# A change to a kernel

A Trainium2 kernel in raw Bass. Each change is traced through the code before it is run; then its result is given, and at the end why.

## The inputs

The reference program's inputs, by name, type and shape:

~~~text
x: float32 [3125, 32]
src: int32 [100000]
dst: int32 [100000]
edge_attr_16: float32 [100000, 16]
L0_gnn_kernel: float32 [16, 1024]
L0_gnn_bias: float32 [1024]
L1_gnn_W1: float32 [48, 48]
L1_gnn_b1: float32 [48]
L1_gnn_W2: float32 [32, 48]
L1_gnn_b2: float32 [32]
~~~

## The kernel

This version passes the check below. Parts that the changes do not touch are left out, as marked.

~~~python
from contextlib import ExitStack
import concourse.bass as bass
import numpy as np
from concourse import mybir
F32 = mybir.dt.float32
F32R = mybir.dt.float32r
BF16 = mybir.dt.bfloat16
I16 = mybir.dt.int16
U8 = mybir.dt.uint8
I32 = mybir.dt.int32
ALU = mybir.AluOpType
ACT = mybir.ActivationFunctionType
AX = mybir.AxisListType
EDGE_TILE = 125
GROUP_TILES = 4
GROUP = EDGE_TILE * GROUP_TILES
SUPER_GROUPS = 2
SUPER = GROUP * SUPER_GROUPS
NODE_TILE = 128
BANK = 512
# ... lines 21 to 28 left out
CLOSE_CHUNKS = 2
CLOSE_PARTS = 96
CLOSE_ROWS = CLOSE_CHUNKS * CLOSE_PARTS
# ... lines 32 to 48 left out
def gnn_program(nc, x_nodes, src_rows, dst_rows, src_cols, dst_cols, bond_rows, w1_node, consts, shapes,
                node_row, x_tiles, node_kernel, span_starts, out):
    N, D = out.shape
    E = src_rows.shape[0]
    BOND = bond_rows.shape[0]
    HID = w1_node.shape[1]
    TILES = E // EDGE_TILE
    GROUPS = E // GROUP
    SUPERS = E // SUPER
# ... lines 58 to 65 left out
    CHUNKS = BOND * D // 128
# ... lines 67 to 76 left out
    def sem(name):
        return top.enter_context(nc.semaphore(name))
# ... lines 79 to 103 left out
    spread_close_sb = sb(top, "spread_close_sb", [128, CLOSE_CHUNKS, 128], F32R)
# ... lines 105 to 111 left out
    kernel_cols, bias_sb, w2_sb, b2_sb, sum_quarters_sb, sum_parts_cols, identity_sb, close_node, node_id, b1_cols = columns(
        consts_sb, [CHUNKS * D, D, D, D, 2 * D, D + 1, 128, CLOSE_CHUNKS, HALF_TILES, 1])
# ... lines 114 to 123 left out
    with ExitStack() as ctx:
# ... lines 125 to 139 left out
        bank = sb(ctx, "bank", [PREP, PER], F32)
# ... lines 141 to 165 left out
        spread_bond_cols, spread_x_f, spread_close_cols, w_node_f, w_edge_f = columns(shapes_sb, [CHUNKS * 128, 128, CLOSE_CHUNKS * 128, HID, HID])
        spread_bond_f = spread_bond_cols.rearrange("p (c n) -> p c n", c=CHUNKS)
        spread_close_f = spread_close_cols.rearrange("p (c n) -> p c n", c=CLOSE_CHUNKS)
# ... lines 169 to 192 left out
        with nc.Block() as block:
# ... lines 194 to 247 left out
            def _(act):
                act.dma_start(node_kernel_sb[:, :], node_kernel).then_inc(kernel_loaded, 16)
                act.dma_start(x_tiles_sb[:, :, :], x_tiles).then_inc(kernel_loaded, 16)
                for h in range(NODE_TILES):
                    act.wait_ge(edge_made, h + 1)
                    nc.scalar.activation(edge_rows[:, h, :].rearrange("p (a r) -> p a r", a=2), edge_ps[:, h % EDGE_PS, :, 0:ROW * D // 2],
                                         ACT.Copy).then_inc(edge_copied, 1)
# ... lines 255 to 259 left out
                nc.scalar.activation(halves[:, :, 1, :], half_f[:, :, :], ACT.Copy).then_inc(halves_ready, 1)
# ... lines 261 to 263 left out
                for to, of in ((spread_close_sb[:, :, :], spread_close_f[:, :, :]), (spread_bond_sb[:, :, :], spread_bond_f[:, :, :]), (spread_x_sb[:, :], spread_x_f[:, :]),
                               (w1_node_parts[:, 0, 0:HID], w_node_f[:, :]), (w_edge_high[:, :], w_edge_f[:, :])):
                    nc.scalar.activation(to, of, ACT.Copy).then_inc(consts_high, 1)
# ... lines 267 to 323 left out
    messages = sb(top, "messages", [EDGE_TILE, TILES, D], F32)
    def far_parts(ctx, name, index, bond, bond_whole, turned, turned_ps, send_ps, spread_ps, index_loaded, bond_loaded, bond_stored, bond_cleared,
                  bond_high, bond_split, slot_free, turned_done, turned_copied, send_done, send_copied, store_bonds, load_bonds, store_last_bonds, bond_low):
# ... lines 327 to 335 left out
        gather_ps = spread_ps[:, 0:SUPER_GROUPS, :]
        bond_ps = spread_ps[:, SUPER_GROUPS:SUPER_GROUPS + CHUNKS, :]
# ... lines 338 to 351 left out
        SUPER_TILES = SUPER_GROUPS * GROUP_TILES
# ... lines 353 to 362 left out
        def sync_part(sp):
            def body(s, slot):
# ... lines 365 to 370 left out
                sp.dma_start(index[:, slot, :], row_table[ROWS_DST:ROWS_DST + 1, bass.ds(start, SUPER)].partition_broadcast(128)).then_inc(index_loaded[slot], 16)
# ... lines 372 to 379 left out
                for half in range(HALVES):
                    sp.dma_start(mask[half * 64:half * 64 + 64, slot, :],
                                 half_table[0, half:half + 1, bass.ds(start, SUPER)].partition_broadcast(64)).then_inc(mask_loaded[slot], 16)
            paired_loop(sp, SUPERS, body)
            store_last_bonds(sp)
            sp.wait_ge(nodes_loaded, 32)
        def vector_part(dve):
# ... lines 387 to 412 left out
            paired_loop(dve, SUPERS, body)
            groups(SUPERS - 1, 1)
        def scalar_part(act):
            H = HALF_TILES
            def evacuate(s, slot):
                act.wait_ge(pick_used, s * H + H)
                wait(act, gather_ready, s * SUPER_GROUPS)
                for k in range(SUPER_GROUPS):
                    nc.scalar.activation(raw[:, k * GROUP:(k + 1) * GROUP], gather_ps[:, k, 0:GROUP], ACT.Copy).then_inc(raw_ready, 1)
            def copy_turned(s, slot):
                act.wait_ge(turned_done, s * TURNS + TURNS)
                nc.scalar.activation(turned[:, slot, :, :], by_group(turned_ps), ACT.Copy).then_inc(turned_copied, 1)
            def copy_sent(s):
                act.wait_ge(send_done, s + 1)
                nc.scalar.activation(messages[:, bass.ds(s * SUPER_TILES, SUPER_TILES), :],
                                     send_ps[:, 0:SUPER_TILES * D].rearrange("p (t d) -> p t d", d=D), ACT.Copy).then_inc(send_copied, 1)
            def bond_parts(s, slot):
# ... lines 430 to 432 left out
                nc.scalar.activation(bond[:, slot, :], bond_whole[:, slot, :], ACT.Copy).then_inc(bond_high, 1)
            def finish(s, slot, more=None):
# ... lines 435 to 440 left out
                if not first_use(s):
                    copy_sent(s - 1)
# ... lines 443 to 448 left out
            def copy_x(i, k, s):
# ... lines 450 to 452 left out
                nc.scalar.activation(x_sb[:, k, :], gather_ps[:, k, 0:GROUP], ACT.Copy).then_inc(x_copied, 1)
            paired_loop(act, SUPERS, body)
            finish(SUPERS - 1, 1)
            copy_turned(SUPERS - 1, 1)
            copy_sent(SUPERS - 1)
        def tensor_part(pe):
# ... lines 459 to 472 left out
            def turn(left, right, start, stop):
                for t in range(GROUP_TILES):
                    last = nc.tensor.matmul(by_group(turned_ps)[t * D:(t + 1) * D, :, :], left, right[:, :, t * EDGE_TILE:(t + 1) * EDGE_TILE],
# ... lines 476 to 485 left out
            def send(s, slot):
                pe.wait_ge(turned_copied, s + 1)
                wait(pe, send_copied, s)
                for k in range(SUPER_GROUPS):
                    last = nc.tensor.transpose(send_ps[:, k * 128:(k + 1) * 128], turned[:, slot, k, :], identity_sb[:, :])
                last.then_inc(send_done, 1)
# ... lines 492 to 512 left out
            paired_loop(pe, SUPERS, body)
            turn_outer(SUPERS - 1, 0)
            turn_outer(SUPERS - 1, 1)
            send(SUPERS - 1, 1)
        def pool_part(pool):
# ... lines 518 to 540 left out
            paired_loop(pool, SUPERS, body)
            finish(SUPERS - 1, 1, SUPERS)
        return sync_part, vector_part, scalar_part, tensor_part, pool_part
    def message_stage():
# ... lines 545 to 547 left out
        turned_ps = pb(ctx, name("turned_ps"), [128, BANK])
        send_ps = pb(ctx, name("send_ps"), [128, BANK])
        spread_ps = pb(ctx, name("spread_ps"), [128, SUPER_GROUPS + CHUNKS, BANK])
# ... lines 551 to 560 left out
        send_done = sem(name("send_done"))
        send_copied = sem(name("send_copied"))
        SUPER_TILES = SUPER_GROUPS * GROUP_TILES
        def store_bonds(sp, s, slot, start):
# ... lines 565 to 567 left out
            sp.dma_start(bond_parts_dram[:, bass.ds(start, SUPER)], bond[at:at + SPLIT * BOND, slot, :].bitcast(F32)).then_inc(bond_stored[slot], 16)
        def load_bonds(sp, slot, start):
            for at in BONDS_AT[:SPLIT]:
                sp.dma_start(bond_whole[at:at + BOND, slot, :], bond_rows[:, bass.ds(start, SUPER)]).then_inc(bond_loaded[slot], 16)
        def store_last_bonds(sp):
            for slot in range(2):
                store_bonds(sp, SUPERS + slot, slot, (SUPERS - 2 + slot) * SUPER)
            for slot in range(2):
                sp.wait_ge(bond_stored[slot], 16 * (SUPERS // 2))
        def bond_low(slot):
            low = bond[64:128, slot, :]
            nc.gpsimd.tensor_tensor(low, bond_whole[64:128, slot, :], low, ALU.subtract).then_inc(bond_split, 1)
        far_ctx = ExitStack()
        index = sb(far_ctx, name("index"), [128, 2, SUPER], I16)
        bond = sb(far_ctx, name("bond"), [128, 2, SUPER], F32R)
        bond_whole = sb(far_ctx, name("bond_whole"), [128, 2, SUPER], F32)
        far = far_parts(far_ctx, name, index, bond, bond_whole, turned, turned_ps, send_ps[0:EDGE_TILE, :], spread_ps, index_loaded, bond_loaded, bond_stored, bond_cleared,
                        bond_high, bond_split, slot_free, turned_done, turned_copied, send_done, send_copied, store_bonds, load_bonds, store_last_bonds, bond_low)
        far_ctx.close()
        CHUNK_SUPERS = 4
        CHUNK = CHUNK_SUPERS * SUPER
        BOND_CHUNKS = (SUPERS - EARLY_SUPERS) // CHUNK_SUPERS
        table_rows = sb(ctx, name("table_rows"), [128, TABLE_SLOTS, PIECES, CLOSE_CHUNKS, D], F32)
        product = sb(ctx, name("product"), [128, 2, CLOSE_CHUNKS, SUPER], F32)
        near = sb(ctx, name("near"), [CLOSE_PARTS, TABLE_SLOTS, SUPER], U8)
        PAIR_SLOTS = TABLE_SLOTS // 2
        bonds = sb(ctx, name("bonds"), [128, PAIR_SLOTS, 2, SUPER], F32R)
        chunk_whole = sb(ctx, name("chunk_whole"), [128, CHUNK // BOND_SEGMENTS], F32)
        chunk_high = sb(ctx, name("chunk_high"), [128, CHUNK // BOND_SEGMENTS], F32R)
        chunk_low = sb(ctx, name("chunk_low"), [128, CHUNK // BOND_SEGMENTS], F32R)
        table_loaded = [sem(name(f"table_loaded{i}")) for i in range(TABLE_SLOTS)]
        ones_set = sem(name("ones_set"))
        product_cleared = sem(name("product_cleared"))
        table_cleared = sem(name("table_cleared"))
        spread_done = sem(name("spread_done"))
        product_done = sem(name("product_done"))
        chunk_loaded = sem(name("chunk_loaded"))
        high_done = sem(name("high_done"))
        low_done = sem(name("low_done"))
        chunk_stored = sem(name("chunk_stored"))
        chunk_ready = sem(name("chunk_ready"))
        chunk_free = sem(name("chunk_free"))
        def fourfold_loop(engine, body, first=1, last=1):
            rounds = SUPERS // TABLE_SLOTS
            for s in range(first * TABLE_SLOTS):
                body(s, s % TABLE_SLOTS)
            with engine.Fori(first, rounds - last) as r:
                for slot in range(TABLE_SLOTS):
                    body(r * TABLE_SLOTS + slot, slot)
            for s in range((rounds - last) * TABLE_SLOTS, SUPERS):
                body(s, s % TABLE_SLOTS)
        def rounds(s, slot):
            return s // TABLE_SLOTS + 1 if isinstance(s, int) else (s - slot) // TABLE_SLOTS + 1
        def early(s, n):
            return isinstance(s, int) and s < n
        SYNC_PIECES, SCALAR_PIECES = range(PIECES // 2), range(PIECES // 2, PIECES)
        def load_rows(engine, queue, s, slot, pieces):
            _, first_rows = nc.values_load_multi_w_load_instructions(
                piece_first[0:1, bass.ds(s * PIECES + pieces.start, len(pieces))], engines=[queue], min_val=0, max_val=(N - 1) * ROW,
                skip_runtime_bounds_check_because="a dst is below N")
            for w, row in zip(pieces, first_rows):
                engine.dma_start(table_rows[0:CLOSE_PARTS, slot, w, :, :], edge_table[bass.ds(row, CLOSE_ROWS), :].rearrange("(p c) d -> p c d", c=CLOSE_CHUNKS)
                                 ).then_inc(table_loaded[slot], 16)
        def sync_close(sp):
            def edges(s, pair):
                start = s * SUPER if isinstance(s, int) else sp.snap(s * SUPER)
                if not early(s, EARLY_SUPERS) and pair == 0:
                    sp.wait_ge(chunk_stored, s * (32 // CHUNK_SUPERS) - 32 * (EARLY_SUPERS // CHUNK_SUPERS - 1))
                    sp.sem_inc(slot_free, 1)
                if first_use(s):
                    sp.wait_ge(ones_set, 1)
                if not early(s, TABLE_SLOTS):
                    sp.wait_ge(spread_done, s * CLOSE_CHUNKS - (TABLE_SLOTS - 2) * CLOSE_CHUNKS)
                    sp.sem_inc(slot_free, 1)
                sp.dma_start(bonds[0:SPLIT * BOND, pair, :, :].rearrange("b s e -> b (s e)").bitcast(F32), bond_parts_dram[:, bass.ds(start, 2 * SUPER)]).then_inc(bond_loaded[pair], 16)
            def numbers(s, pair):
                start = s * SUPER if isinstance(s, int) else sp.snap(s * SUPER)
                if not early(s, TABLE_SLOTS):
                    sp.wait_ge(product_done, s * CLOSE_CHUNKS - (TABLE_SLOTS - 2) * CLOSE_CHUNKS)
                    sp.sem_inc(slot_free, 1)
                sp.dma_start(near[:, pair * 2:pair * 2 + 2, :], near_table[0:1, bass.ds(start, 2 * SUPER)].partition_broadcast(CLOSE_PARTS)
                             ).then_inc(index_loaded[pair], 16)
            def body(s, slot):
                if slot % 2 == 0:
                    edges(s, slot // 2)
                if not early(s, TABLE_SLOTS):
                    sp.wait_ge(turned_done, s * CLOSE_CHUNKS - (TABLE_SLOTS - 1) * CLOSE_CHUNKS)
                    sp.sem_inc(slot_free, 1)
                load_rows(sp, mybir.EngineType.SP, s, slot, SYNC_PIECES)
                if slot % 2 == 0:
# ... lines 658 to 666 stand in the diff
                    dve.wait_ge(spread_done, s * CLOSE_CHUNKS + c + 1)
                    by_group = lambda a: a.rearrange("p (k e) -> p k e", e=GROUP)
# ... lines 669 to 691 stand in the diff
                    load_rows(act, mybir.EngineType.Activation, s - 1 + TABLE_SLOTS, (slot - 1) % TABLE_SLOTS, SCALAR_PIECES)
# ... lines 693 to 701 stand in the diff
                    last = nc.tensor.matmul(spread_ps[:, SUPER_GROUPS * c + k, 0:GROUP], spread_close_sb[:, c, :],
                                            bonds[:, slot // 2, slot % 2, k * GROUP:(k + 1) * GROUP], start=True, stop=True)
                last.then_inc(spread_done, 1)
            def turn(s, slot, c):
                to = turn_bank(slot)[:, 0:SUPER_GROUPS * EDGE_TILE]
                for j in range(2):
                    for w in range(GROUP_TILES):
                        q = w * 2 + j
                        last = nc.tensor.matmul(to[w * D:(w + 1) * D, j * PIECE:(j + 1) * PIECE], table_rows[:, slot, q, c, :],
                                                product[:, slot % 2, c, q * PIECE:(q + 1) * PIECE],
                                                start=c == 0 and j == 0, stop=c == CLOSE_CHUNKS - 1, skip_group_check=True)
                last.then_inc(turned_done, 1)
            def send(s, slot):
                pe.wait_ge(turned_copied, s + 1)
                for j in range(2):
                    last = nc.tensor.transpose(send_bank(slot)[0:EDGE_TILE, j * 128:(j + 1) * 128], turned[:, slot % 2, j, :], identity_sb[:, :])
                last.then_inc(send_done, 1)
            def body(s, slot):
                pe.wait_ge(bond_loaded[slot // 2], rounds(s, slot) * 16)
                for c in range(CLOSE_CHUNKS):
                    if not early(s, 1):
                        pe.wait_ge(product_done, s * CLOSE_CHUNKS - CLOSE_CHUNKS + c + 1)
                    spread(s, slot, c)
                    if c == 1 and not early(s, 2):
                        send(s - 2, slot)
                    if not early(s, 1):
                        before = (slot - 1) % TABLE_SLOTS
                        if c == 0 and first_use(s - 1):
                            pe.wait_ge(product_cleared, 1)
                            pe.wait_ge(table_cleared, 1)
                        if c == 0:
                            pe.wait_ge(table_loaded[before], rounds(s - 1, before) * 16 * PIECES)
                        turn(s - 1, before, c)
            pe.wait_ge(ones_set, 1)
            fourfold_loop(pe, body)
            send(SUPERS - 2, 0)
            last_slot = (SUPERS - 1) % TABLE_SLOTS
            pe.wait_ge(table_loaded[last_slot], rounds(SUPERS - 1, last_slot) * 16 * PIECES)
            for c in range(CLOSE_CHUNKS):
                pe.wait_ge(product_done, (SUPERS - 1) * CLOSE_CHUNKS + c + 1)
                turn(SUPERS - 1, last_slot, c)
            send(SUPERS - 1, 1)
        def pool_close(pool):
            by_segment = lambda a: a.rearrange("b (s c) -> s b c", s=BOND_SEGMENTS)
            def load(i):
                start = EARLY_SUPERS * SUPER + i * CHUNK
                pool.dma_start(chunk_whole[:, :], by_segment(bond_rows[:, bass.ds(start, CHUNK)])).then_inc(chunk_loaded, 16)
            def split(i, more):
                start = EARLY_SUPERS * SUPER + i * CHUNK
                pool.wait_ge(chunk_loaded, i * 16 + 16)
                wait(pool, chunk_stored, i * 32)
                pool.sem_inc(chunk_free, 1)
                nc.gpsimd.tensor_copy(chunk_high[:, :], chunk_whole[:, :]).then_inc(high_done, 1)
                pool.wait_ge(high_done, i + 1)
                nc.gpsimd.tensor_tensor(chunk_low[:, :], chunk_whole[:, :], chunk_high[:, :], ALU.subtract).then_inc(low_done, 1)
                pool.wait_ge(low_done, i + 1)
                pool.sem_inc(chunk_ready, 1)
                if more:
                    load(i + 1)
                for part, of in ((bond_parts_dram[0:BOND, :], chunk_high), (bond_parts_dram[BOND:, :], chunk_low)):
                    pool.dma_start(by_segment(part[:, bass.ds(start, CHUNK)]), of[:, :].bitcast(F32)).then_inc(chunk_stored, 16)
            load(0)
            nc.gpsimd.memset(table_rows[CLOSE_PARTS:128, :, :, :, :], 0.0).then_inc(table_cleared, 1)
            pool.wait_ge(table_cleared, 1)
            split(0, True)
            with pool.Fori(1, BOND_CHUNKS - 1) as i:
                split(i, True)
            split(BOND_CHUNKS - 1, False)
            pool.wait_ge(chunk_stored, 32 * BOND_CHUNKS)
        far_sync, far_vector, far_scalar, far_tensor, far_pool = far
        def pool_far(pool):
            nc.gpsimd.memset(bond_whole[:, :, :], 0.0).then_inc(bond_cleared, 1)
            far_pool(pool)
        def close_or_far(engine, close_part, far_part):
            flag = engine.value_load(is_close[0:1, 0:1], min_val=0, max_val=1)
            with engine.If(flag > 0):
                close_part(engine)
            with engine.Else():
                far_part(engine)
        with ctx, nc.Block() as block:
            @block.sync
            def _(sp):
                close_or_far(sp, sync_close, far_sync)
            @block.gpsimd
            def _(pool):
                close_or_far(pool, pool_close, pool_far)
            @block.vector
            def _(dve):
                close_or_far(dve, vector_close, far_vector)
            @block.scalar
            def _(act):
                close_or_far(act, scalar_close, far_scalar)
            @block.tensor
            def _(pe):
                close_or_far(pe, tensor_close, far_tensor)
    def normalize(dve, step, part, at, value, square, stat, root, variance_done, root_done):
        v = nc.vector
# ... lines 799 to 810 left out
    def source_stage():
# ... lines 812 to 844 left out
        with inner, nc.Block() as block:
            @block.scalar
            def _(act):
                def high(s, slot):
                    wait(act, masked_done, s - 1)
                    nc.scalar.activation(parts[:, slot % 2, :, 0:D], messages[:, bass.ds(s * BATCH, BATCH), :], ACT.Copy).then_inc(high_done, 1)
                def distance(s, n):
                    t = ACT_TILES[n]
                    wait(act, place_used, s * BATCH - BATCH + t + 1)
                    nc.scalar.activation(place[:, t, :], node_iota[:, 0:QUARTER_NODES], ACT.Abs, bias=src_quarter_col[:, bass.ds(s * BATCH + t, 1)],
# ... lines 855 to 871 left out
            def _(dve):
                def low(s, slot):
                    dve.wait_ge(high_done, s + 1)
                    nc.vector.tensor_tensor(parts[:, slot % 2, :, D:2 * D], messages[:, bass.ds(s * BATCH, BATCH), :], parts[:, slot % 2, :, 0:D],
                                            ALU.subtract).then_inc(low_done, 1)
                def mask(s, slot):
# ... lines 878 to 880 left out
                    nc.vector.tensor_tensor(masked[:, slot % SLOTS, :, :, :], parts[:, slot % 2, :, :].unsqueeze(2).to_broadcast(shape),
                                            quarter_mask[:, bass.ds(s * BATCH, BATCH), :].unsqueeze(3).to_broadcast(shape), ALU.mult).then_inc(masked_done, 1)
                def put(s, n):
                    t = VECTOR_TILES[n]
                    wait(dve, place_used, s * BATCH - BATCH + t + 1)
                    nc.vector.tensor_scalar(place[:, t, :], node_iota[:, 0:QUARTER_NODES], src_quarter_col[:, bass.ds(s * BATCH + t, 1)],
# ... lines 887 to 963 left out
        with ctx, nc.Block() as block:
            @block.scalar
            def _(act):
                nc.scalar.activation(by_half(sums[:, 0, :]), sums_ps[:, 0, :, 0:HALF_QUARTER], ACT.Copy).then_inc(sums_copied, 1)
                def copy_nodes(b):
                    act.wait_ge(nodes_turned, b + 1)
                    at = slice(b * BANK_TURNS, min((b + 1) * BANK_TURNS, TURNS))
                    nc.scalar.activation(nodes_sb[:, at, :], node_ps[:, b, 0:(at.stop - at.start) * NODE_TILE].rearrange("p (g n) -> p g n", n=NODE_TILE),
                                         ACT.Copy).then_inc(nodes_copied, 1)
# ... lines 973 to 978 left out
                for b, at in hidden_banks:
# ... lines 980 to 982 left out
                    nc.scalar.activation(hidden_sb[:, at, :], hidden_ps(b, at.stop - at.start), ACT.Copy).then_inc(hidden_copied, 1)
# ... lines 984 to 1042 left out
    def hidden_stage():
        ctx = ExitStack()
        name = lambda n: f"{n}_m1"
        PAIRS = SUPERS // 2
# ... lines 1047 to 1049 left out
        SUPER_TILES = SUPER_GROUPS * GROUP_TILES
        FIRST_LOOKED_UP = PAIRS * SUPER_TILES
# ... lines 1052 to 1057 left out
        node_rows = sb(ctx, name("node_rows"), [EDGE_TILE, 2, SUPER_TILES, HID], F32)
# ... lines 1059 to 1062 left out
        turned_ps = pb(ctx, name("turned_ps"), [128, BANK])
        send_ps = pb(ctx, name("send_ps"), [EDGE_TILE, BANK])
# ... lines 1065 to 1082 left out
        send_done = sem(name("send_done"))
        send_copied = sem(name("send_copied"))
# ... lines 1085 to 1103 left out
        with ctx, nc.Block() as block:
            @block.sync
            def _(sp):
                def body(s, slot):
# ... lines 1108 to 1113 left out
                    sp.dma_start(index[:, slot, :], row_table[ROWS_SRC:ROWS_SRC + 1, bass.ds(start, SUPER)].partition_broadcast(128)).then_inc(index_loaded[slot], 16)
# ... lines 1115 to 1118 left out
                    for at, of in BOND_COPIES:
                        sp.dma_start(bond[at:at + of.shape[0], LOOKED_UP, slot, :].bitcast(F32), of[:, bass.ds(second, SUPER)]).then_inc(bond_loaded[LOOKED_UP][slot], 16)
                    wait(sp, gather_ready, s - 1)
                    sp.sem_inc(slot_free, 1)
                    for half in range(HALVES):
                        sp.dma_start(mask[half * 64:half * 64 + 64, slot, :],
                                     half_table[1, half:half + 1, bass.ds(start, SUPER)].partition_broadcast(64)).then_inc(mask_loaded[slot], 16)
                    wait(sp, hidden_done, (in_turn(PICKED, s - 2) + 1) * SUPER_GROUPS)
                    sp.sem_inc(slot_free, 1)
                    for at, of in BOND_COPIES:
                        sp.dma_start(bond[at:at + of.shape[0], PICKED, slot, :].bitcast(F32), of[:, bass.ds(start, SUPER)]).then_inc(bond_loaded[PICKED][slot], 16)
# ... lines 1130 to 1132 left out
            def _(pool):
                pool.wait_ge(src_loaded, 16)
                for s in range(PAIRS):
                    slot = s % 2
                    wait(pool, hidden_done, (in_turn(LOOKED_UP, s - 2) + 1) * SUPER_GROUPS)
                    for t in range(SUPER_TILES):
                        at = s * SUPER_TILES + t
                        pool.indirect_dma_start(node_rows[:, slot, t, :], None, hidden_table,
                                                bass.IndirectOffsetOnAxis(src_id[:, at:at + 1], 0)).then_inc(rows_landed[slot], 16)
# ... lines 1142 to 1162 left out
            def _(act):
# ... lines 1164 to 1176 left out
                def copy_turned(kind, s):
                    act.wait_ge(turned_done, in_turn(kind, s) + 1)
                    nc.scalar.activation(turned[:, 1 - kind, :, :], by_group(turned_ps), ACT.Copy).then_inc(turned_copied, 1)
                def copy_sent(kind, s):
                    act.wait_ge(send_done, in_turn(kind, s) + 1)
                    tile = s * SUPER_TILES + (FIRST_LOOKED_UP if kind == LOOKED_UP else 0)
                    nc.scalar.activation(messages[:, bass.ds(tile, SUPER_TILES), :],
                                         send_ps[:, 0:SUPER_TILES * D].rearrange("p (t d) -> p t d", d=D), ACT.Copy).then_inc(send_copied, 1)
                def body(s, slot):
# ... lines 1186 to 1189 left out
                    if not first_use(s):
                        relu(PICKED, s - 1, 0)
                        relu(PICKED, s - 1, 1)
                        copy_sent(LOOKED_UP, s - 1)
# ... lines 1194 to 1199 left out
                    if not first_use(s):
                        copy_sent(PICKED, s - 1)
# ... lines 1202 to 1206 left out
                copy_sent(LOOKED_UP, PAIRS - 1)
                copy_turned(PICKED, PAIRS - 1)
                copy_sent(PICKED, PAIRS - 1)
            @block.tensor
            def _(pe):
                def turn(kind, s):
                    pe.wait_ge(relu_done, (in_turn(kind, s) + 1) * SUPER_GROUPS)
                    wait(pe, turned_copied, in_turn(kind, s))
                    for t in range(GROUP_TILES):
                        last = nc.tensor.matmul(by_group(turned_ps)[t * D:(t + 1) * D, :, :], w2_sb[:, :], hidden[:, :, t * EDGE_TILE:(t + 1) * EDGE_TILE],
                                                start=True, stop=True, skip_group_check=True)
                    last.then_inc(turned_done, 1)
                def send(kind, s):
                    pe.wait_ge(turned_copied, in_turn(kind, s) + 1)
                    wait(pe, send_copied, in_turn(kind, s))
                    for k in range(SUPER_GROUPS):
                        last = nc.tensor.transpose(send_ps[:, k * 128:(k + 1) * 128], turned[:, 1 - kind, k, :], identity_sb[:, :])
                    last.then_inc(send_done, 1)
# ... lines 1225 to 1236 left out
                def hide_looked_up(s, slot, k):
                    hide_bond(LOOKED_UP, s, slot, k)
                    pe.wait_ge(rows_landed[slot], times(s, slot) * 16 * SUPER_TILES)
# ... lines 1240 to 1274 left out
    def target_stage():
# ... lines 1276 to 1302 left out
        def vector_part(dve, near):
# ... lines 1304 to 1307 left out
            def rest_parts(s, slot):
                dve.wait_ge(high_done, s + 1)
                nc.vector.tensor_tensor(rest[:, slot, :, :], messages[:, bass.ds(s * BATCH, BATCH), :], parts[:, slot, :, 0:D],
# ... lines 1311 to 1319 left out
            def body_far(s, slot):
                rest_parts(s, slot)
                low_parts(s, slot)
                for t in range(BATCH):
                    q = s * BATCH + t
                    wait(dve, parts_free, q + 1 - RING)
                    nc.vector.tensor_scalar(place[:, t % RING, :], node_iota[:, :], dst_col[:, bass.ds(q, 1)], None, ALU.is_equal).then_inc(place_ready, 1)
# ... lines 1327 to 1331 left out
        def tensor_part(pe, near):
# ... lines 1333 to 1336 left out
            def body(s, slot):
                if near:
                    _, column = nc.values_load_multi_w_load_instructions(
                        first[0:1, bass.ds(s * BATCH_GROUPS, BATCH_GROUPS)], engines=[mybir.EngineType.PE], min_val=0,
# ... lines 1341 to 1344 left out
                for t in range(BATCH):
                    if near:
                        at = [(bass.ds(column[t // GROUP_TILES], WINDOW_NODES), near_place[:, slot, :, t, :])]
# ... lines 1348 to 1361 left out
        with inner, nc.Block() as block:
# ... lines 1363 to 1366 left out
            def _(act):
                def body(s, slot):
                    wait(act, place_ready, s - 1)
                    nc.scalar.activation(dst_near[:, slot, :, :], dst_near_col[:, bass.ds(s * BATCH, BATCH)].unsqueeze(2).to_broadcast([EDGE_TILE, BATCH, RUN]),
                                         ACT.Copy).then_inc(dst_ready, 1)
                    wait(act, parts_free, s * BATCH - BATCH)
                    nc.scalar.activation(parts[:, slot, :, 0:D], messages[:, bass.ds(s * BATCH, BATCH), :], ACT.Copy).then_inc(high_done, 1)
                    act.wait_ge(rest_done, s + 1)
                    nc.scalar.activation(parts[:, slot, :, D:2 * D], rest[:, slot, :, :], ACT.Copy).then_inc(middle_done, 1)
# ... lines 1376 to 1401 left out
        with ctx, nc.Block() as block:
            @block.scalar
            def _(act):
                for b in range(0, ACC_BANKS, 2):
                    n = SPAN if b < ACC_BANKS - 1 else NODES - b * SPAN
                    nc.scalar.activation(sums[:, b * SPAN:b * SPAN + n], sums_ps[:, b * BANK:b * BANK + n], ACT.Copy).then_inc(sums_copied, 1)
# ... lines 1408 to 1457 left out
def laid_out(x, src, dst, edge_attr_16, L0_gnn_kernel, L0_gnn_bias, L1_gnn_W1, L1_gnn_b1, L1_gnn_W2, L1_gnn_b2):
    a = {k: np.asarray(v) for k, v in locals().items()}
    x, src, dst, bond = a["x"], a["src"], a["dst"], a["edge_attr_16"]
    D, E, BOND = x.shape[1], src.shape[0], bond.shape[1]
# ... lines 1462 to 1467 left out
    close_row = np.arange(128)[:, None] * CLOSE_CHUNKS + np.arange(CLOSE_CHUNKS)[None, :]
# ... lines 1469 to 1513 left out
~~~

## The check

Each version is built for the chip and then run in the instruction-level simulator with its race detector on. The run must end, and the outputs must be finite and agree with the reference within bounds. A version can fail by a data race, a semaphore race, a deadlock, NaN or inf, wrong values, a read of memory that it has not written, or a refusal by the build. The simulator fills memory that was never written with NaN and refuses most reads of bytes that still belong to an earlier tile. The race detector takes semaphore waits and drains, with what follows from them, as order. Queue order serves between TensorE's matmuls and transposes, except in the row-tile case below; on another engine it does not order a compute instruction's write after an earlier compute instruction's read, whatever the distance. It also counts as data races, when nothing orders them, two engines on one PSUM bank and 32-partition quadrant, reads included; two matmuls from different row tiles of one tiling mode into one bank and quadrant; and two Pool instructions in which different Q7 cores both read or both write the same 16 partitions, the cores being counted from each operand's start partition. A wait on an engine's compute instruction covers its earlier compute instructions. Most reads of SBUF or PSUM bytes last written under another tensor's name are refused, padding included.

## Change 1, to the kernel above

~~~diff
--- before.py
+++ after.py
@@ -658,9 +658,17 @@
                     numbers(s, slot // 2)
             fourfold_loop(sp, body, first=EARLY_SUPERS // TABLE_SLOTS)
             sp.wait_ge(nodes_loaded, 32)
+        def turn_bank(slot):
+            return (turned_ps, send_ps)[slot % 2]
+        def send_bank(slot):
+            return spread_ps[:, SUPER_GROUPS * CLOSE_CHUNKS + slot % 2, :]
         def vector_close(dve):
             nc.vector.memset(bonds[:, :, :, :].bitcast(F32), 1.0).then_inc(ones_set, 1)
             nc.vector.memset(product[CLOSE_PARTS:128, :, :, :], 0.0).then_inc(product_cleared, 1)
+            def copy_sent(s, slot):
+                dve.wait_ge(send_done, s + 1)
+                nc.vector.tensor_copy(messages[:, bass.ds(s * SUPER_TILES, SUPER_TILES), :].rearrange("p (w j) d -> p j w d", j=2),
+                                      send_bank(slot)[0:EDGE_TILE, 0:SUPER_TILES * D].rearrange("p (j w d) -> p j w d", j=2, d=D)).then_inc(send_copied, 1)
             def body(s, slot):
                 dve.wait_ge(index_loaded[slot // 2], rounds(s, slot) * 16)
                 for c in range(CLOSE_CHUNKS):
@@ -669,23 +677,17 @@
                     nc.vector.scalar_tensor_tensor(out=by_group(product[0:CLOSE_PARTS, slot % 2, c, :]), in0=by_group(near[:, slot, :]), scalar=close_node[0:CLOSE_PARTS, c:c + 1],
                                                    in1=spread_ps[0:CLOSE_PARTS, SUPER_GROUPS * c:SUPER_GROUPS * (c + 1), 0:GROUP],
                                                    op0=ALU.is_equal, op1=ALU.mult).then_inc(product_done, 1)
+                if not early(s, 2):
+                    copy_sent(s - 2, slot)
             fourfold_loop(dve, body)
-        def turn_bank(slot):
-            return (turned_ps, send_ps)[slot % 2]
-        def send_bank(slot):
-            return spread_ps[:, SUPER_GROUPS * CLOSE_CHUNKS + slot % 2, :]
+            copy_sent(SUPERS - 2, 0)
+            copy_sent(SUPERS - 1, 1)
         def scalar_close(act):
             def copy_turned(s, slot):
                 act.wait_ge(turned_done, s * CLOSE_CHUNKS + CLOSE_CHUNKS)
                 nc.scalar.activation(turned[:, slot % 2, :, :], turn_bank(slot)[:, 0:SUPER_GROUPS * EDGE_TILE].rearrange("p (j e) -> p j e", e=EDGE_TILE),
                                      ACT.Copy).then_inc(turned_copied, 1)
-            def copy_sent(s, slot):
-                act.wait_ge(send_done, s + 1)
-                nc.scalar.activation(messages[:, bass.ds(s * SUPER_TILES, SUPER_TILES), :].rearrange("p (w j) d -> p j w d", j=2),
-                                     send_bank(slot)[0:EDGE_TILE, 0:SUPER_TILES * D].rearrange("p (j w d) -> p j w d", j=2, d=D), ACT.Copy).then_inc(send_copied, 1)
             def body(s, slot):
-                if not early(s, 2):
-                    copy_sent(s - 2, slot)
                 if not early(s, 1):
                     copy_turned(s - 1, slot - 1)
                 if not (isinstance(s, int) and (s < 1 or s - 1 + TABLE_SLOTS >= SUPERS)):
@@ -693,9 +695,7 @@
             for s in range(TABLE_SLOTS):
                 load_rows(act, mybir.EngineType.Activation, s, s, SCALAR_PIECES)
             fourfold_loop(act, body, last=EARLY_SUPERS // TABLE_SLOTS)
-            copy_sent(SUPERS - 2, 0)
             copy_turned(SUPERS - 1, 1)
-            copy_sent(SUPERS - 1, 1)
         def tensor_close(pe):
             def spread(s, slot, c):
                 for k in range(SUPER_GROUPS):
~~~

### Trace

1. The diff in order.
 - Hunk 1: `turn_bank` and `send_bank` move up unchanged. A `copy_sent` appears under `vector_close`: it waits on `send_done`, copies `spread_ps` bank 4 + slot%2 into `messages`, and increments `send_copied`.
 - Hunk 2: the DVE body calls `copy_sent(s - 2, slot)` after both products, and two calls follow the loop. ScalarE loses its `copy_sent` and the wait inside it.
 - Hunk 3: the scalar tail keeps only `copy_turned(SUPERS - 1, 1)`.

2. Legality of the new operand. VectorE may read PSUM and write SBUF, with one PSUM input, fp32 throughout. Both sides are [125, 2, 4, D]: SUPER_TILES = 8 and j = 2 give w = 4. `messages` is indexed with `s` on VectorE elsewhere too (`low`). Names resolve, since both helpers precede their use. Closed.

3. Is there a cycle? DVE trip s waits for `spread_done` 2s+1 and 2s+2, then `send_done` s-1. PE trip s issues spread(s,0), turn(s-1,0), spread(s,1), send(s-2), turn(s-1,1), and waits for `product_done` no higher than 2s, which is trip s-1's second product. send(s-2) waits for `turned_copied` s-1, made by ScalarE after `turned_done` 2s-2, reached in PE trip s-1. At s = 2: DVE needs `send_done` 1, PE gives it after `product_done` 4 and `turned_copied` 1. No cycle.

4. The removed ScalarE wait: what now protects `turned[:, slot % 2]`? copy_turned(s) overwrites what send(s-2) read. It waits for `turned_done` 2s+2, from turn(s,1) in PE trip s+1, issued after send(s-1) and send(s-2). The Trainium skill's TensorE page says matmuls complete in program order, so the wait covers both. For the last super, turn(SUPERS-1,1) also follows send(SUPERS-3). Reloading `table_rows` still follows `turned_done` 2s through copy_turned(s-1). Closed.

5. `send` in the close branch waits only `pe.wait_ge(turned_copied, s + 1)`, never on `send_copied`. Before the change ScalarE ran copy_sent(s-1) ahead of copy_turned(s), so `turned_copied` s+1 also proved that copy_sent(s-2) had emptied the bank. That implication is gone. Does `product_done` replace it inside the loop? send(s) is in PE trip s+2 after `product_done` 2s+4, product(s+1,1). DVE ran copy_sent(s-2) at the end of trip s, ahead of product(s+1,0). Example s = 2: send(2) to bank 4 follows `product_done` 8; copy_sent(0) ended trip 2, before the product that made 7. The wait covers it. A middle trip, s = 10: `product_done` 24, copy_sent(8) before 23. The loop is ordered.

6. The tail breaks this pattern. PE's last trip, s = SUPERS-1, waits for `product_done` up to 2(SUPERS-1), the second product of super SUPERS-2. Then `send(SUPERS - 2, 0)` runs at once and writes bank 4. Its earlier reader is copy_sent(SUPERS-4), issued by DVE at the end of trip SUPERS-2, after the product that satisfied that wait. The next DVE product increment, 2·SUPERS-1, is awaited only after this send. With SUPERS = 16 as an illustration: send(14) follows `product_done` 30, while copy_sent(12) runs between increments 30 and 31.

7. Could another chain order it? `turned_copied` SUPERS-1 comes from ScalarE, which waits on `turned_done`, a PE product. The row loads follow `turned_done`; sync's `near` loads follow `product_done` at most 2(SUPERS-2)-4, its bond loads `spread_done`. None includes the DVE copy. The PE write of bank 4 and the DVE read share bank, quadrants and bytes, unordered.

8. The last send too: `send(SUPERS - 1, 1)` writes bank 5 after `product_done` 2·SUPERS. copy_sent(SUPERS-3), reader of bank 5, follows that very product on DVE. `turned_copied` SUPERS says nothing of that DVE copy. Also unordered.

9. Other places. `product` reuse is ordered by `spread_done`: turn(s-2,c) precedes spread(s,c). `send_copied` has no close-branch waiter in the printed lines, and the far branch is the alternative of an If. No semaphore fault follows.

10. Weighing: no build objection, cycle or uninitialised read emerged. Two PSUM bank reuses in the tail lack any semaphore order; the missing edge does not depend on timing, whether or not the instructions actually overlap. The Trainium skill's PSUM page calls for semaphore guarding by bank and quadrant between TensorE and VectorE. The forecast is a data race on bank 4, then bank 5, provided the tested input takes the close branch.

Verdict before the run: it fails with a data race (chance of passing: 7 in 100).

### Result

The version failed with a data race.

~~~text
PsumBankConflict: PSUM bank conflict (core 0): PE WRITE(spread_ps_m0) and the earlier DVE READ(spread_ps_m0) both use PSUM bank 6, partitions 0-31, and nothing orders them: the earlier instruction is DVE instruction #338 and engine PE is only synchronized with DVE instructions through #337.
Prior Instruction I-1451 : DVE TensorCopy wait:S[send_done_m0]>=97 out=[dt.float32@messages_set+24576:[[25600, 125], [32, 2], [64, 4], [1, 32]]] in=[dt.float32@spread_ps_m0_set+2048:[[3072, 125], [1, 256]]]  update:S[send_copied_m0]++1
Current Instruction I-2854 :  PE Matmult wait:S[turned_copied_m0]>=99 out=[dt.float32@spread_ps_m0_set+2048:[[3072, 125], [1, 128]]] in=[dt.float32@consts_sb_set+321:[[465, 128], [1, 128]], dt.float32@turned_m0_set:[[500, 128], [1, 125]]] start_tensor_calc=True stop_tensor_calc=True is_transpose=True tile_size=(128, 128) tile_position=(0, 0) 
~~~

## Trying a fix

Steps 6 and 8 found this. `send_done_m0` >= 97 marks the DVE copy as copy_sent(96), and `turned_copied_m0` >= 99 the PE transpose as send(98), so SUPERS is 100; `spread_ps_m0` + 2048 is its bank 4, PSUM bank 6. Each tail send needs its own `send_copied` wait: 97, then 98.

~~~diff
--- before.py
+++ after.py
@@ -735,4 +735,5 @@
             pe.wait_ge(ones_set, 1)
             fourfold_loop(pe, body)
+            pe.wait_ge(send_copied, SUPERS - 3)
             send(SUPERS - 2, 0)
             last_slot = (SUPERS - 1) % TABLE_SLOTS
@@ -741,4 +742,5 @@
                 pe.wait_ge(product_done, (SUPERS - 1) * CLOSE_CHUNKS + c + 1)
                 turn(SUPERS - 1, last_slot, c)
+            pe.wait_ge(send_copied, SUPERS - 2)
             send(SUPERS - 1, 1)
         def pool_close(pool):
~~~

Count 97 includes copy_sent(96) and count 98 includes copy_sent(97), the last readers of the two banks. Neither wait closes a cycle: copy_sent(97) needs only `send_done` 98, which send(97) gives in the last PE trip. Later increments come from the same DVE queue, after the counted ones, so no semaphore race follows. Inside the loop `product_done` already gives the order. The remaining risk is a second fault in left-out code. Chance of passing: 93 in 100.

The patched version passed the check.

The run confirms the cure for the race on bank 4; the patched version was not run on a chip. The second wait was not tested alone. The cause's "needs its own" is false: one wait for 98 before `send(SUPERS - 2, 0)` would cover both sends. The forecast's "needs only `send_done` 98" is also false: `copy_sent(97)` also follows trip 99's products, hence `spread_done` 200, which PE's last trip supplies. The move to VectorE stays; nothing beyond the missing order is added.

## Why change 1 failed

A PE write into a PSUM bank and quadrant that another engine read earlier must be ordered after that read, by semaphore waits or drains and what follows from them. That rule is in the check, and the Trainium skill's PSUM page agrees: guard by bank and quadrant. In the passing kernel ScalarE made both copies in order, so the `turned_copied` count that let `send(98)` start also covered `copy_sent(96)`.

On a chip the transpose could overwrite unread messages or collide with the read. Harm is real if they overlap; not run.

The trace in hindsight. Step 6 decided it, and its pattern with 16 supers (30, then 31) becomes 198, then 199 with 100. Step 5, which also holds, found the loop ordered by `product_done`. Step 7's "at most 2(SUPERS-2)-4" rests on TABLE_SLOTS = 4, whose line is left out. Step 10's proviso about the close branch is settled: the message's instructions belong to it. Step 8's second race, `send(99)` after `product_done` 200 against `copy_sent(97)`, follows from the printed lines, but no message names it; the patched version guards it with the wait for `send_copied` 98.

To carry over. When a PSUM evacuation moves to another engine, list which waits relied on the old engine's order between that copy and its neighbours, and test the bank's reuse in the loop's tail as well as in its body, where another semaphore may cover it by chance.
